# A change to a kernel

A Trainium2 kernel in raw Bass. Each change is traced through the code before it is run; then its result is given, and at the end why.

## The kernel

This version passes the check below. Parts that the changes do not touch are left out, as marked.

~~~python
from contextlib import ExitStack
import numpy as np
import concourse.bass as bass
from concourse import mybir
F32 = mybir.dt.float32
F32R = mybir.dt.float32r
BF16 = mybir.dt.bfloat16
I32 = mybir.dt.int32
U32 = mybir.dt.uint32
ALU = mybir.AluOpType
ACT = mybir.ActivationFunctionType
AX_X = mybir.AxisListType.X
P = 128
H = 256
KH = H // P
B, S = 32, 32
N = B * S
NT = N // P
HALF = N // 2
BG = P // S
SUBJ = 8
# ... lines 22 to 24 left out
CAP = max(1, int(1.25 * (N * 2 / E0)))
# ... lines 26 to 29 left out
L0, COND, SH = 0, 1, 2
# ... lines 31 to 33 left out
SLOT_TILES = N * K1 // P + E1 - 1
# ... lines 35 to 38 left out
GU_N = 2 * I_EXP
SLOT_COLS = SLOT_TILES + SLOT_TILES % 2
ROUTE_N = 2 * SLOT_COLS
NA = 4
OH_HALF = K1 // 2
# ... lines 44 to 47 left out
WMAX = max(WIDTH.values())
# ... lines 49 to 52 left out
SM_SPLIT = SM_BD + H
SM_R0 = 0
SM_R1 = SM_R0 + KH * E0
R_N = SM_R1 + KH * LOGIT1
WD_CUT = -(-K1 * NT * (SLOT_COLS + ROUTE_N) // (4 * H))
WD_EXPERTS = ((WD_CUT, E1), (0, WD_CUT))
X_TOK_AT = 6 * 2 * H
CS_ID, CS_TRI, CS_N = 0, P, 2 * P
# ... lines 61 to 67 stand in the diff
CT_TOK = CT_TILE + SLOT_COLS
CT_DUMP = CT_TOK + NT * K1
CT_P1 = CT_DUMP + SLOT_TILES
CT_N = CT_P1 + 1
W1_PIECES = NC[COND]
# ... lines 73 to 75 left out
def build(nc, d):
    with ExitStack() as ctx:
        def sb(name, shape, dt=F32):
            return ctx.enter_context(nc.sbuf_tensor(name, shape, dt))
        def sem(name):
            return ctx.enter_context(nc.semaphore(name))
        cst = sb("cst", [P, CS_N])
        cst0 = sb("cst0", [P, CI_N])
        idx_i = sb("idx_i", [P, B], I32)
        idx_f = sb("idx_f", [P, B])
        tri = sb("tri", [P, P], BF16)
        ones = sb("ones", [P, P], BF16)
        cst1 = sb("cst1", [P, CT_N])
        def sb_under(name, shape, dt):
            with nc.sbuf_tensor(name, shape, dt) as store:
# ... lines 91 to 93 left out
        w1_gu1 = sb("w1_gu1", [P, E1 * GU_N])
        oh_val_store = sb_under("oh_val_store", [P, K1 * NT * (SLOT_COLS + ROUTE_N)], BF16)
        lora_store = sb_under("lora_store", [P, E1 * 2 * H], F32R)
        w1_dn = sb("w1_dn", [P, E1 * 2 * H])
        def carve(store, sizes):
            at, parts_of = 0, []
            for n in sizes:
                parts_of.append(store[:, at:at + n])
                at += n
# ... lines 103 to 110 stand in the diff
        la_hi, small_hi, la_lo = carve(lora_store, [2 * N, SM_SPLIT, 2 * N])
        small_lo = lora_store[:, E1 * 2 * H - SM_SPLIT:]
        x_tok = x_tok.rearrange("p (t h) -> p t h", t=NT)
        la = la.rearrange("p (j n) -> p j n", j=2)
# ... lines 115 to 130 stand in the diff
        r_ex = sb("r_ex", [P, NT, E1 + 1 + K1])
        r_w = sb("r_w", [P, NT, K1])
        r_logit = sb("r_logit", [P, NT, LOGIT1])
        r_sum = sb("r_sum", [P, NT])
        r_rec = sb("r_rec", [P, NT])
# ... lines 136 to 144 left out
        sg_b = sb("sg_b", [P, N])
        multi = sb("multi", [P, NT, E1], BF16)
        r_cmp = sb("r_cmp", [P, E1, E1])
# ... lines 148 to 154 left out
        slot_i = sb("slot_i", [P, K1, NT], I32)
        place_i = sb("place_i", [P, 2, K1, NT], I32)
# ... lines 157 to 162 left out
        own = sb("own", [1, SLOT_TILES], I32)
        empty = sb("empty", [P, SLOT_TILES])
        choice = sb("choice", [P, SLOT_TILES], I32)
        y_row = sb("y_row", [P, SLOT_TILES])
        get_i = sb("get_i", [P, SLOT_TILES], I32)
        get = sb("get", [P, SLOT_TILES], I32)
        put = sb("put", [P, SLOT_TILES], U32)
        w_raw = [sb(f"w_raw{i}", [P, WMAX]) for i in range(2)]
        w_hi = [sb(f"w_hi{i}", [P, WMAX], F32R) for i in range(2)]
        w_lo = [sb(f"w_lo{i}", [P, WMAX], F32R) for i in range(2)]
        silu = [sb(f"silu{i}", [P, HALF]) for i in range(2)]
        hid = [sb(f"hid{i}", [P, HALF]) for i in range(2)]
        hid_hi = [sb(f"hid_hi{i}", [P, HALF], F32R) for i in range(2)]
        hid_lo = [sb(f"hid_lo{i}", [P, HALF], F32R) for i in range(2)]
        oh_row = oh_row_store[:].rearrange("p (r k t) -> p r k t", k=K1, t=NT)
        oh_tile, oh_val = carve(oh_val_store, [K1 * NT * SLOT_COLS, K1 * NT * ROUTE_N])
# ... lines 179 to 186 stand in the diff
        xgT_lo = [sb(f"xgT_lo{i}", [P, P], F32R) for i in range(2)]
        xgT_1 = [sb(f"xgT_1{i}", [P, P]) for i in range(2)]
        t_silu = [silu[i][:, 0:I_EXP] for i in range(2)]
        t_hid = [hid[i][:, 0:I_EXP] for i in range(2)]
        t_hidT = [sb(f"t_hidT{i}", [HALF_I, 2, P]) for i in range(2)]
        t_out = [w_raw[i][:, q * H:(q + 1) * H] for i, q in ((0, 1), (1, 0), (1, 1), (0, 0))]
        base = act_f[:].rearrange("p k n -> p (k n)").rearrange("p (t h) -> p t h", t=NT)
        late_f = xT[:].rearrange("p k n -> p (k n)")
        late_silu = [silu[0][:], silu[1][:], late_f[:, 0:HALF], late_f[:, HALF:2 * HALF]]
        late_hid = [hid[0][:], hid[1][:], late_f[:, 2 * HALF:3 * HALF], late_f[:, 3 * HALF:]]
        diags = w1_dn[:, 3 * K1 * H:3 * K1 * H + (NT - ON_PE) * K1 * P]
        own_cmp = act_f[0:1, 0, 0:SLOT_TILES * E1].rearrange("p (i e) -> p i e", e=E1)
        y_in = [v.rearrange("p (k h) -> p k h", k=K1) for v in carve(w1_gu1, [K1 * H] * 5) + carve(w1_dn, [K1 * H] * 3)]
        def bank(name):
            return ctx.enter_context(nc.psum_tensor(name, [P, 512], F32))
        Y = [[bank(f"y{m}{s}") for s in range(2)] for m in range(KH)]
# ... lines 203 to 208 stand in the diff
        xgT_ps = [GU[1][1][:, i * H:(i + 1) * H] for i in range(2)]
# ... lines 210 to 216 stand in the diff
        s_w1 = [sem(f"w1_split_landed{k}") for k in range(W1_PIECES)]
        s_w1g, s_w1d = sem("w1_whole_landed"), sem("w1_down_landed")
        s_w1h, s_w1l = sem("w1_hi_ready"), sem("w1_lo_ready")
        s_x2t, s_x2c, s_x2 = sem("x2_turned"), sem("x2_in_sbuf"), sem("x2_in_dram")
        s_ohs, s_slot, s_ids = sem("slot_onehots"), sem("slots_done"), sem("ids_ready")
# ... lines 222 to 232 left out
        s_out = sem("out_written")
        s_whi, s_whd = sem("w_hi_ready"), sem("w_hi_down_ready")
        s_wg, s_w = sem("w_gate_up_split"), sem("w_split")
        s_small = sem("small_split")
        s_g, s_u, s_d = sem("gate_done"), sem("up_done"), sem("down_done")
# ... lines 238 to 244 stand in the diff
        s_cb16 = sem("consts_ready")
        s_logit, s_lgc, s_rlg, s_exp = sem("logits_done"), sem("logits_read"), sem("shifted_ready"), sem("exp_done")
        s_oh, s_rank = sem("onehot_ready"), sem("rank_done")
        s_cmb, s_cmbT, s_cmbS = sem("comb_ready"), sem("combT_done"), sem("combT_split_in_sbuf")
        s_cmbF, s_sel, s_sprd, s_sprS = sem("combT_in_sbuf"), sem("sel_ready"), sem("comb_spread"), sem("comb_spread_sbuf")
# ... lines 250 to 255 left out
        sum_ps = [GU[0][0], GU[0][1], GU[1][0], GU[1][1]]
# ... lines 257 to 259 left out
        def half(s):
            return slice(s * HALF, (s + 1) * HALF)
# ... lines 262 to 265 left out
        def pair(st, n, s):
            return GU[s if st == L0 or isinstance(n, int) and n == 2 * C0[COND] + 1 else 0]
        def run_tiles(step):
            for i in range(SLOT_TILES):
                step(i, i % RING)
        def gu_cols(st):
            return slice(0, 2 * KIN[st] * P)
        def split_cols(q):
# ... lines 274 to 283 stand in the diff
        def tile(i):
            return bass.ds(i, 1)
        def isa(i, lo):
            return not isinstance(i, int) or i >= lo
# ... lines 288 to 290 left out
            for c in range(first, last):
                chunk(C0[st] + c, (C0[st] + c) % 2)
        def wait_pos(eng, s, v):
            if not isinstance(v, int) or v > 0:
# ... lines 295 to 303 stand in the diff
                wait_pos(sp, s_w, c - 1)
                sp.dma_start(w_raw[par][:, 0:WIDTH[st]], d["w"][st][bass.ds(c - C0[st], 1)]
                             .rearrange("a p n -> (a p) n")).then_inc(s_raw[par], 16)
            def raw_first(st):
                for c in range(C0[st], C0[st] + 2):
                    raw(st, c, c % 2)
            def combs(st, c, par):
                wait_pos(sp, s_h, 2 * c - 2)
                for e, a, b in comb_rows(c):
# ... lines 313 to 319 stand in the diff
            sp.dma_start(small, d["small"]).then_inc(s_in["small"], 16)
            for c in range(2, 4):
                raw(L0, c, c % 2)
            sp.dma_start(xT[:], d["xT"]).then_inc(s_in["xT"], 16)
            sp.wait_ge(s_cmbF, 2)
            sp.dma_start(d["scr"], combT[0:E0, :]).then_inc(s_scr, 16)
            sp.wait_ge(s_scr, 16)
# ... lines 327 to 333 left out
            sp.dma_start(cst1[:], d["cst1"]).then_inc(s_in["cst1"], 16)
            raw_first(COND)
            sp.wait_ge(s_h, 2 * NC[L0])
            def w1_piece(k):
                n = W1_EXP * GU_N
                sp.dma_start(w1_raw[:, k * n:(k + 1) * n], d["w1_gu"][:, k * n:(k + 1) * n]).then_inc(s_w1[k], 16)
                at = E1 * GU_N + k * n
                sp.dma_start(w1_gu1[:, k * n:(k + 1) * n], d["w1_gu"][:, at:at + n]).then_inc(s_w1g, 16)
# ... lines 342 to 351 left out
            sp.wait_ge(s_x2c, 4)
            sp.dma_start(d["x2"].rearrange("(t p) h -> p t h", p=P), x_tok[:]).then_inc(s_x2, 16)
            raw(SH, C0[SH] + 4, C0[SH] % 2)
            sp.wait_ge(s_bd, 2)
            sp.wait_ge(s_x2, 16)
            def w1_dn_piece(k):
                w = slice(*(e * 2 * H for e in WD_EXPERTS[k]))
                sp.dma_start(w1_dn[0:HALF_I, w], d["w1_dn"][:, w]).then_inc(s_w1d, 16)
            w1_dn_piece(0)
            sp.wait_ge(s_slot, 2)
            w1_dn_piece(1)
            c, par = C0[SH] + 5, (C0[SH] + 5) % 2
            sp.wait_ge(s_w, c - 1)
            for w in (tail_cols, dn_cols(SH)):
                sp.dma_start(w_raw[par][:, w], d["w"][SH][c - C0[SH], :, w]).then_inc(s_raw[par], 16)
            for j in range(RING):
                sp.wait_ge(s_y[j], 16 * len(range(j, SLOT_TILES, RING)))
            for t in range(NT):
                sp.dma_start(y_in[t], d["y_k"][0:N * K1].rearrange("(n k) h -> n k h", k=K1)[t * P:(t + 1) * P]
                             ).then_inc(s_fin[t], 16)
            for t in range(NT):
                sp.wait_ge(s_fadd[t], K1 + 1 if t < ON_PE else 2)
                sp.dma_start(d["out"][t * P:(t + 1) * P], base[:, t]).then_inc(s_out, 16)
# ... lines 375 to 383 stand in the diff
                    nc.gpsimd.tensor_tensor(w_lo[par][:, w], w_raw[par][:, w], w_hi[par][:, w].bitcast(F32),
                                            ALU.subtract).then_inc(split, 1)
            low(L0, 0, 0)
            low(L0, 1, 1)
            pool.wait_ge(s_in["small"], 16)
            nc.gpsimd.tensor_copy(small_hi[:], small).then_inc(s_small, 1)
            pool.wait_ge(s_small, 1)
            nc.gpsimd.tensor_tensor(small_lo[:], small, small_hi[:].bitcast(F32),
# ... lines 392 to 406 left out
            def gather(i, j):
                if i >= XG:
                    pool.wait_ge(t_xT, i - XG + 1)
                nc.gpsimd.indirect_dma_start(xg[j], None, d["x2"], bass.IndirectOffsetOnAxis(ap=get[:, i:i + 1], axis=0)
                                             ).then_inc(t_in[j], 16)
            def scatter(i, j):
                pool.wait_ge(t_put, i + 1)
                nc.gpsimd.indirect_dma_start(d["y_k"], bass.IndirectOffsetOnAxis(ap=put[:, i:i + 1], axis=0), t_out[j], None
# ... lines 415 to 426 left out
        def _(act):
            A = nc.scalar
            def round_gate_up(st, c, par):
# ... lines 430 to 432 left out
                A.activation(w_hi[par][:, w], w_raw[par][:, w], ACT.Copy).then_inc(s_whi, 1)
            def round_down(st, c, par):
                wait_pos(act, s_d, 2 * c - 2)
                w = dn_cols(st)
                A.activation(w_hi[par][:, w], w_raw[par][:, w], ACT.Copy).then_inc(s_whd, 1)
            def round_weights(st, c, par):
                round_gate_up(st, c, par)
                round_down(st, c, par)
# ... lines 441 to 452 left out
            def chunk_of(st, nxt=None):
                def chunk(c, par):
                    for s in range(2):
                        silu_of(st, 2 * c + s, s)
                        hid_high(st, 2 * c + s, s)
                        if s == (nxt == COND):
                            round_weights(st if nxt is None else nxt, c + 1, 1 - par)
                return chunk
            def units(st, first):
# ... lines 462 to 477 stand in the diff
                silu_of(L0, n, n % 2)
                if n == 1:
                    for s in range(2):
                        act.wait_ge(s_cmbS, s + 1)
# ... lines 482 to 492 left out
            for s in range(2):
                for m in range(KH):
                    act.wait_ge(s_x1, s * KH + m + 1)
                    A.activation(act_hi[:, m, half(s)], xT[:, m, half(s)], ACT.Copy).then_inc(s_acth, 1)
# ... lines 497 to 536 left out
            sized(round_weights, 1)
# ... lines 538 to 555 left out
            def step(i, j):
# ... lines 557 to 569 left out
                if isinstance(i, int) and i == 2:
# ... lines 571 to 573 left out
                    A.activation(w_hi[par][:, tail_cols], w_raw[par][:, tail_cols], ACT.Copy).then_inc(s_whi, 1)
            run_tiles(step)
            act.wait_ge(t_hd, SLOT_TILES)
            for u in range(4):
# ... lines 578 to 582 left out
                gate = GU[s][0][0:SH_TAIL if tail else P]
                A.activation(late_silu[u][rows(tail)], gate, ACT.Silu).then_inc(s_silu, 1)
                if u == 1:
                    act.wait_ge(t_dn, SLOT_TILES)
                    for t in range(ON_PE, NT):
                        for k in range(K1):
                            A.activation(diag(t, k), cst[:, CS_ID:CS_ID + P], ACT.Copy, scale=r_w[:, t, k:k + 1]).then_inc(s_diag, 1)
        @block.vector
        def _(dve):
            count = [0]
            def chain(ins):
                count[0] += 1
                ins.then_inc(s_chain, 1)
# ... lines 596 to 620 stand in the diff
            V.memset(ones[:], 1.0).then_inc(s_cb16, 1)
            dve.wait_ge(s_in["sel"], 16)
            V.tensor_copy(sel[0:CB_N], sel_raw[0:CB_N]).then_inc(s_sel, 1)
            def act_low(base, src):
                for s in range(2):
# ... lines 626 to 629 left out
            def shift(lg, ne):
                chain(V.reduce_max(r_max[:], lg, axis=AX_X))
                return V.tensor_tensor(r_lg[:, :, 0:ne], lg, r_max[:].unsqueeze(2).broadcast_to([P, NT, ne]),
                                       ALU.subtract)
            def softmax(ne, j):
                dve.wait_ge(s_exp, j)
                chain(V.reduce_sum(r_sum[:], r_ex[:, :, 0:ne], axis=AX_X))
                chain(V.reciprocal(r_rec[:], r_sum[:]))
                chain(V.tensor_tensor(r_gate[:, :, 0:ne], r_ex[:, :, 0:ne],
                                      r_rec[:].unsqueeze(2).broadcast_to([P, NT, ne]), ALU.mult))
# ... lines 640 to 649 left out
            def onehot(out, ne, k):
                iota = cst0[:, CI_IOTA:CI_IOTA + ne].unsqueeze(1).broadcast_to([P, NT, ne])
                return V.tensor_tensor(out[:, k, :, 0:ne], iota,
                                       r_idf[:, :, k].unsqueeze(2).broadcast_to([P, NT, ne]), ALU.is_equal)
# ... lines 654 to 657 left out
            def product(st, n, s, out, tail=False):
# ... lines 659 to 661 left out
                V.tensor_tensor(out[rows(tail)], silu[s][rows(tail)], up[rows(tail)], ALU.mult).then_inc(s_prod, 1)
            def weigh(st, c, par, s, src):
# ... lines 664 to 668 left out
                V.tensor_tensor(hid[s][:], src[:], comb_b[par][:, half(s)], ALU.mult).then_inc(s_h, 1)
# ... lines 670 to 674 left out
            def unit(st, c, par, s, tail=False):
                n = 2 * c + s
                product(st, n, s, prod[s] if st == L0 else hid[s], tail)
                if st == L0:
                    weigh(st, c, par, s, prod[s])
# ... lines 680 to 689 left out
            product(L0, 0, 0, prod[0])
# ... lines 691 to 693 left out
            for k in range(K0):
                ins = V.scalar_tensor_tensor(out=r_kept[:, k, :, 0:E0], in0=rank[:, k], scalar=float(CAP),
                                             in1=r_ohb[:, k], op0=ALU.is_le, op1=ALU.mult)
            chain(ins)
            for k in range(K0):
                ins = V.tensor_tensor(r_oh[:, k, :, 0:E0], r_kept[:, k, :, 0:E0],
                                      r_top[:, :, k].unsqueeze(2).broadcast_to([P, NT, E0]), ALU.mult)
# ... lines 701 to 706 left out
            product(L0, 1, 1, prod[1])
            product(L0, 2, 0, prod[2])
            product(L0, 3, 1, prod[3])
            for s in range(2):
                weigh(L0, 0, 0, s, prod[s])
# ... lines 712 to 714 left out
            for s in range(2):
                weigh(L0, 1, 1, s, prod[2 + s])
# ... lines 717 to 719 left out
            dve.wait_ge(s_in["xT"], 16)
            for s in range(2):
                dve.wait_ge(s_d, 2 * C0[COND] - 1 + s)
                for m in range(KH):
                    V.tensor_tensor(xT[:, m, half(s)], xT[:, m, half(s)], Y[m][s][:], ALU.add).then_inc(s_x1, 1)
                for m in range(KH):
                    dve.wait_ge(s_acth, 4 + s * KH + m + 1)
                    V.tensor_tensor(act_lo[:, m, half(s)], xT[:, m, half(s)], act_hi[:, m, half(s)].bitcast(F32),
                                    ALU.subtract).then_inc(s_actl, 1)
            dve.wait_ge(s_cb16, 3)
            def keep_adapter(j, s, ps):
                mask = lmask[:, s * B // 2:(s + 1) * B // 2].unsqueeze(2).broadcast_to([P, B // 2, S])
                V.tensor_tensor(la[:, j, half(s)].rearrange("p (b t) -> p b t", t=S),
                                ps[:].rearrange("p (b t) -> p b t", t=S), mask, ALU.mult).then_inc(s_lam, 1)
# ... lines 734 to 745 left out
            dve.wait_ge(s_in["cst1"], 16)
            V.tensor_copy(row_e[:], cst1[:, CT_ROW:CT_ROW + P].unsqueeze(2).broadcast_to([P, P, NT])).then_inc(s_ct, 1)
            V.tensor_copy(tile_e[:], cst1[:, CT_TILE:CT_TILE + SLOT_COLS].unsqueeze(2).broadcast_to([P, SLOT_COLS, NT])
                          ).then_inc(s_ct, 1)
            V.tensor_copy(planes[:].rearrange("p k t -> p (k t)"), cst1[:, CT_TOK:CT_TOK + NT * K1]).then_inc(s_ct, 1)
# ... lines 751 to 768 left out
            def weights_low(k, w, rounded, split):
# ... lines 770 to 772 left out
                V.tensor_tensor(w_lo[par][:, w], w_raw[par][:, w], w_hi[par][:, w].bitcast(F32),
# ... lines 774 to 788 left out
            dim = [P, K1, NT, E1]
            chain(V.tensor_tensor(r_oh[:], cst0[:, CI_IOTA:CI_IOTA + E1].unsqueeze(1).unsqueeze(1).broadcast_to(dim),
                                  r_idf[:, :, 0:K1].rearrange("p t k -> p k t").unsqueeze(3).broadcast_to(dim), ALU.is_equal))
# ... lines 792 to 794 left out
            V.tensor_tensor(r_lg[:, :, 0:E1], r_logit[:, :, 0:E1], peak.broadcast_to([P, NT, E1]), ALU.subtract)
            V.tensor_scalar(r_lg[:, :, E1], r_logit[:, :, E1], -1.0, None, ALU.mult)
            V.tensor_tensor(r_lg[:, :, E1 + 1:], r_top[:, :, 0:K1], peak.broadcast_to([P, NT, K1]),
# ... lines 798 to 800 left out
            dim = [P, E1, NT]
            chain(V.tensor_tensor(r_thr[:], count_ps.unsqueeze(2).broadcast_to(dim),
                                  cst1[:, CT_THR:CT_THR + NT].unsqueeze(1).broadcast_to(dim), ALU.is_gt))
            chain(V.reduce_sum(tiles[:], r_thr[:], axis=AX_X))
            chain(V.tensor_tensor(r_cmp[:], tiles[:].unsqueeze(1).broadcast_to([P, E1, E1]),
                                  cst1[:, CT_LT:CT_LT + E1 * E1].rearrange("p (e f) -> p e f", e=E1), ALU.mult))
            chain(V.reduce_sum(ahead[:], r_cmp[:], axis=AX_X))
            V.tensor_tensor(upto[:], ahead[:], tiles[:], ALU.add)
            chain(V.tensor_scalar(first[:], ahead[:], float(P), -1.0, ALU.mult, ALU.add))
            chain(V.tensor_tensor(slot[:], rank1_ps.rearrange("p (t e) -> p t e", t=NT),
                                  first[:].unsqueeze(1).broadcast_to([P, NT, E1]), ALU.add))
            shared_prod(0, 1)
            chain(V.tensor_tensor(r_kept[:].rearrange("p k t e -> p k (t e)"), r_oh[:].rearrange("p k t e -> p k (t e)"),
                                  slot[:].rearrange("p t e -> p (t e)").unsqueeze(1).broadcast_to([P, K1, NT * E1]),
                                  ALU.mult))
            shared_low(0, 1)
            chain(V.reduce_sum(slot_k[:], r_kept[:], axis=AX_X))
# ... lines 818 to 822 left out
            def slot_rows(h):
                ks, dim = slice(h * OH_HALF, (h + 1) * OH_HALF), [P, P, OH_HALF, NT]
                V.tensor_tensor(oh_row[:, :, ks], row_e[:].unsqueeze(2).broadcast_to(dim),
                                place[:, 0, ks].unsqueeze(1).broadcast_to(dim), ALU.is_equal)
            def slot_values(h):
                ks, dim = slice(h * OH_HALF, (h + 1) * OH_HALF), [P, SLOT_COLS, OH_HALF, NT]
                chain(V.tensor_tensor(oh_tile[:, :, ks], tile_e[:].unsqueeze(2).broadcast_to(dim),
                                      place[:, 1, ks].unsqueeze(1).broadcast_to(dim), ALU.is_equal))
                V.tensor_scalar(oh_val[:, 0, :, ks], oh_tile[:, :, ks], cst1[:, CT_P1:CT_P1 + 1], None, ALU.mult)
                V.tensor_tensor(oh_val[:, 1, :, ks], oh_tile[:, :, ks], planes[:, ks].unsqueeze(1).broadcast_to(dim),
                                ALU.mult).then_inc(s_ohs, 1)
# ... lines 834 to 843 left out
            chain(V.reduce_sum(r_sum[:], r_ex[:, :, 0:E1], axis=AX_X))
            V.reciprocal(sg[:], r_max[:]).then_inc(s_cmb, 1)
            chain(V.reciprocal(r_rec[:], r_sum[:]))
            chain(V.tensor_tensor(r_w[:], r_ex[:, :, E1 + 1:], r_rec[:].unsqueeze(2).broadcast_to([P, NT, K1]), ALU.mult))
            chain(V.reduce_sum(r_sum[:], r_w[:], axis=AX_X))
            chain(V.tensor_scalar(r_sum[:], r_sum[:], 1e-9, None, ALU.max))
            chain(V.reciprocal(r_rec[:], r_sum[:]))
            chain(V.tensor_tensor(r_w[:], r_w[:], r_rec[:].unsqueeze(2).broadcast_to([P, NT, K1]), ALU.mult))
            shared_prod(1, 1)
            dve.wait_ge(s_slot, 2)
            chain(V.reduce_sum(got[:], slot_ps.rearrange("p (j c) -> p c j", j=2)[:, 0:SLOT_TILES], axis=AX_X))
            chain(V.tensor_scalar(get_i[:], got[:], -1.0, 0.0, ALU.add, ALU.max))
            V.tensor_scalar(get[:], get_i[:], N - 1, None, ALU.bitwise_and).then_inc(t_get, 1)
            shared_low(1, 1)
            chain(V.scalar_tensor_tensor(out=empty[:], in0=got[:], scalar=0.0, in1=cst1[:, CT_DUMP:CT_DUMP + SLOT_TILES],
                                         op0=ALU.is_equal, op1=ALU.mult))
            chain(V.tensor_scalar(choice[:], get_i[:], N.bit_length() - 1, None, ALU.arith_shift_right))
            chain(V.scalar_tensor_tensor(out=y_row[:], in0=get[:], scalar=float(K1), in1=choice[:], op0=ALU.mult, op1=ALU.add))
            V.tensor_tensor(put[:], y_row[:], empty[:], ALU.add)
            gate_up_low(3)
            dim = [1, SLOT_TILES, E1]
            V.tensor_tensor(own_cmp, cst1[0:1, CT_TILE:CT_TILE + SLOT_TILES].unsqueeze(2).broadcast_to(dim),
                            upto[0:1, :].unsqueeze(1).broadcast_to(dim), ALU.is_ge).then_inc(s_own, 1)
            shared_prod(2, 0)
            dve.wait_ge(s_own, 1)
            chain(V.reduce_sum(own_f[:], own_cmp, axis=AX_X))
# ... lines 870 to 886 left out
            def gate_shared(s):
                dve.wait_ge(s_sgb, 2)
                dve.wait_ge(s_d, 2 * (C0[SH] + NA) - 1 + s)
                for m in range(KH):
                    V.tensor_tensor(gated[s][:, m], Y[m][s][:], sg_b[:, half(s)], ALU.mult).then_inc(s_gated, 1)
            def add_x1(s):
                dve.wait_ge(s_gated, KH * (s + 1))
                for m in range(KH):
                    V.tensor_tensor(xT[:, m, half(s)], xT[:, m, half(s)], gated[s][:, m], ALU.add).then_inc(s_res, 1)
            gate_shared(0)
            def hidden(i, par):
# ... lines 898 to 900 left out
                V.tensor_tensor(t_hid[par], t_silu[par], gu_ps[par][:, I_EXP:GU_N], ALU.mult).then_inc(t_hd, 1)
# ... lines 902 to 930 left out
            def late_product(u):
# ... lines 932 to 934 left out
                up = GU[s][0 if tail else 1]
                V.tensor_tensor(late_hid[u][rows(tail)], late_silu[u][rows(tail)], up[rows(tail)], ALU.mult).then_inc(s_prod, 1)
            def add_choice(t, k):
# ... lines 938 to 941 left out
                V.scalar_tensor_tensor(out=base[:, t], in0=y_in[t][:, k], scalar=r_w[:, t, k:k + 1], in1=base[:, t],
                                       op0=ALU.mult, op1=ALU.add).then_inc(s_fadd[t], 1)
# ... lines 944 to 947 left out
            def add_shared(t):
# ... lines 949 to 952 left out
                V.scalar_tensor_tensor(out=base[:, t], in0=Y[q // 2][s][:, (q % 2) * H:(q % 2 + 1) * H], scalar=sg[:, t:t + 1],
                                       in1=base[:, t], op0=ALU.mult, op1=ALU.add).then_inc(s_fadd[t], 1)
            dve.wait_ge(t_hT, SLOT_TILES)
            def add_sum(t):
                dve.wait_ge(s_ysum, t - ON_PE + 1)
                dve.wait_ge(s_fadd[t], 1)
                V.tensor_tensor(base[:, t], base[:, t], sum_ps[t - ON_PE][:, 0:H], ALU.add).then_inc(s_fadd[t], 1)
# ... lines 960 to 969 left out
        def _(pe):
            T = nc.tensor
            def mm3(out, w, x, start, stop):
                T.matmul(out, w[0], x[0], start=start, stop=False)
                T.matmul(out, w[0], x[1], start=False, stop=False)
                return T.matmul(out, w[1], x[0], start=False, stop=stop)
            def parts(t, *ix):
# ... lines 977 to 990 stand in the diff
                    if t % 4 == 0:
                        pe.wait_ge(s_actf, done + (t // 4 + 1) * KH)
                    for k in range(KH):
                        last = T.matmul(ps[:, t * ne:(t + 1) * ne], act_f[:, k, t * P:(t + 1) * P],
                                        routers[:, off + k * ne:off + (k + 1) * ne], start=k == 0, stop=k == KH - 1)
                last.then_inc(s_logit, 1)
            eye = cst[:, CS_ID:CS_ID + P]
            def comb_transposed():
                pe.wait_ge(s_cmb, 1)
                for t in range(NT):
                    ins = T.transpose(combT_ps[t // 4][0:CB_N, (t % 4) * P:(t % 4 + 1) * P], comb[:, t], eye)
                    if t % 4 == 3:
                        ins.then_inc(s_cmbT, 1)
            def comb_spread():
                pe.wait_ge(s_sel, 1)
                for c in range(SPREAD):
                    for s in range(2):
# ... lines 1008 to 1010 left out
                        T.matmul(Y[c][s][:], sel[0:CB_N, c * P:(c + 1) * P], combT_r[0:CB_N, half(s)], start=True,
                                 stop=True).then_inc(s_sprd, 1)
            def ranks():
# ... lines 1014 to 1017 left out
                T.matmul(rank_ps[:, 0:total], tri[:], oh, start=True, stop=False)
                for b in range(1, K0 * NT):
                    last = T.matmul(rank_ps[:, b * E0:total], ones[:], oh[:, 0:total - b * E0], start=False,
                                    stop=b == K0 * NT - 1)
                last.then_inc(s_rank, 1)
            def gate_up(st, c, par, s, lora=False, between=None, tail=False):
# ... lines 1024 to 1031 left out
                if tail:
                    for k in range(K):
                        last = mm3(GU[0][s][:], parts((w_hi[par], w_lo[par]), A, slice(k * P, (k + 1) * P)),
# ... lines 1035 to 1037 left out
                for j, done in ((0, s_g), (1, s_u)):
# ... lines 1039 to 1042 left out
                    for k in range(K):
# ... lines 1044 to 1047 left out
                        last = mm3(pair(st, n, s)[j][:], parts((w_hi[par], w_lo[par]), A, slice(off, off + P)),
                                   x, k == 0, k == K - 1)
                    last.then_inc(done, 1)
            def down(st, c, par, s, start=False, stop=False, tail=False):
# ... lines 1052 to 1057 left out
                for m in order:
# ... lines 1059 to 1062 left out
                    last = mm3((Y[m][s] if m < KH else HA[s])[:], parts((w_hi[par], w_lo[par]), rows(tail), slice(off, off + P)),
# ... lines 1064 to 1102 left out
            for s in range(2):
                for j in range(2):
                    for k in range(KH):
# ... lines 1106 to 1108 left out
                        last = mm3(Y[j][s][:], parts(SMALL, A, slice(off, off + P)), parts(ACTV, A, k, half(s)),
# ... lines 1110 to 1118 left out
            for s in range(2):
                pe.wait_ge(s_lal, 4 + s + 1)
                for m in range(KH):
                    off = SM_BD + m * P
                    last = mm3(Y[m][s][:], parts(SMALL, A, slice(off, off + P)), parts(LA, A, 0, half(s)), False, True)
                last.then_inc(s_bd, 1)
            def ranks1():
# ... lines 1126 to 1128 left out
                T.matmul(rank1_ps, tri[:], oh, start=True, stop=False)
                for b in range(1, NT):
                    T.matmul(rank1_ps[:, b * E1:total], ones[:], oh[:, 0:total - b * E1], start=False,
                             stop=b == NT - 1)
                for b in range(NT):
                    last = T.matmul(count_ps, ones[:], oh[:, b * E1:(b + 1) * E1], start=b == 0, stop=b == NT - 1)
                last.then_inc(s_rank, 1)
            def spread_gate(s):
# ... lines 1137 to 1140 left out
                for t in range(NT // 2):
                    q = s * NT // 2 + t
                    last = T.matmul(turn_ps[:, t * P:(t + 1) * P], sg[:, q:q + 1].broadcast_to([P, P]), eye, start=True, stop=True)
                last.then_inc(s_sgp, 1)
            def slots(h):
                pe.wait_ge(s_ohs, h + 1)
                for k in range(h * OH_HALF, (h + 1) * OH_HALF):
                    for t in range(NT):
                        last = T.matmul(slot_ps, oh_row[:, :, k, t], oh_val[:, :, :, k, t], start=k == 0 and t == 0,
                                        stop=k == K1 - 1 and t == NT - 1)
                last.then_inc(s_slot, 1)
            def turn_x2(b):
                if b:
                    pe.wait_ge(s_x2c, b)
                for t in range(2 * b, 2 * b + 2):
                    for m in range(KH):
                        last = T.transpose(turn_ps[:, (t % 2) * H + m * P:(t % 2) * H + (m + 1) * P],
                                           act_f[:, m, t * P:(t + 1) * P], eye)
                last.then_inc(s_x2t, 1)
            def turn_in(i, j):
# ... lines 1161 to 1165 left out
                for k in range(KH):
                    last = T.transpose(xgT_ps[par][:, k * P:(k + 1) * P], xg[j][:, k * P:(k + 1) * P], eye)
# ... lines 1168 to 1201 left out
            def tile_gate_up(i, par, e):
# ... lines 1203 to 1205 left out
                w_hi, w_lo = (w[:, bass.ds(e * GU_N, GU_N)] for w in (w1_hi, w1_lo))
                T.matmul(gu_ps[par], xgT_hi[par][:], w_hi, start=True, stop=False)
                T.matmul(gu_ps[par], xgT_hi[par][:], w_lo, start=False, stop=False)
                pe.wait_ge(t_xTs, i + 1)
                T.matmul(gu_ps[par], xgT_1[par][:], w1_gu1[:, bass.ds(e * GU_N, GU_N)], start=False, stop=False)
                pe.wait_ge(t_xl, i + 1)
                T.matmul(gu_ps[par], xgT_lo[par][:], w_hi, start=False, stop=True).then_inc(t_gu, 1)
            def turn_hidden(i, par):
# ... lines 1214 to 1216 left out
                for k in range(2):
                    last = T.transpose(hidT_ps[par][:, k * P:(k + 1) * P], t_hid[par][:, k * HALF_I:(k + 1) * HALF_I], eye)
                last.then_inc(t_hT, 1)
            def tile_down(i, par, e):
# ... lines 1221 to 1223 left out
                for k in range(2):
                    last = T.matmul(out_ps[par], t_hidT[par][:, k], w1_dn[0:HALF_I, bass.ds((e * 2 + k) * H, H)],
# ... lines 1226 to 1229 left out
            def turn_base(s):
                pe.wait_ge(s_res, KH * (s + 1))
                for t in range(4):
                    for m in range(KH):
                        last = T.transpose(Y[t // 2][s][:, (t % 2) * H + m * P:(t % 2) * H + (m + 1) * P],
                                           xT[:, m, (4 * s + t) * P:(4 * s + t + 1) * P], eye)
# ... lines 1236 to 1270 left out
            def late_gate_up(s):
                k4 = c + NA
                pe.wait_ge(s_wg, k4 + 1)
                for j, done in ((0, s_g), (1, s_u)):
                    for k in range(KH):
                        off = (j * KH + k) * P
                        ins = mm3(GU[s][j][:], parts((w_hi[k4 % 2], w_lo[k4 % 2]), A, slice(off, off + P)),
                                  parts(ACTV, A, k, half(s)), k == 0, k == KH - 1)
                    ins.then_inc(done, 1)
            def late_tail(s):
# ... lines 1281 to 1283 left out
                for k in range(KH):
                    ins = mm3(GU[s][0][:], parts((w_hi[k5 % 2], w_lo[k5 % 2]), A, slice(k * P, (k + 1) * P)),
                              parts(ACTV, A, k, half(s)), k == 0, k == KH - 1)
                ins.then_inc(s_u, 1)
            def late_down(q, s, tail):
                par, u = (c + q) % 2, 2 * (q - NA) + s
                pe.wait_ge(s_prod, 2 * (c + NA) + u + 1)
                for t in range(NT // 2):
                    ins = T.matmul(Y[t // 2][s][:, (t % 2) * H:(t % 2 + 1) * H],
                                   late_hid[u][rows(tail), t * P:(t + 1) * P], w_raw[par][rows(tail), dn_cols(SH)],
# ... lines 1294 to 1305 left out
            for t in range(ON_PE, NT):
                pe.wait_ge(s_diag, (t - ON_PE + 1) * K1)
                pe.wait_ge(s_fin[t], 16)
                for k in range(K1):
                    ins = T.matmul(sum_ps[t - ON_PE][:, 0:H], diag(t, k), y_in[t][:, k], start=k == 0, stop=k == K1 - 1)
                ins.then_inc(s_ysum, 1)
def chunks(gate, up, down):
    k, i = gate.shape
    n = i // P
    def cols(w):
        return w.reshape(k // P, P, n, P).transpose(2, 1, 0, 3).reshape(n, P, k)
    return np.ascontiguousarray(np.concatenate([cols(gate), cols(up), down.reshape(n, P, -1)], axis=2))
def on_partitions(w):
    return w.reshape(KH, P, -1).transpose(1, 0, 2)
def kernel(**inputs):
    import concourse.bacc as bacc
    from concourse.bass_utils import run_bass_kernel_spmd as run
    a = {k: np.asarray(v) for k, v in inputs.items()}
    x = a["x"].reshape(N, H)
    flat = lambda w: w.transpose(1, 0, 2).reshape(w.shape[1], -1)
    w0 = chunks(a["L0_ffn_Wg"].reshape(-1, H).T, a["L0_ffn_Wu"].reshape(-1, H).T,
                a["L0_ffn_Wd"].transpose(0, 2, 1).reshape(-1, H))
    lo_b = lambda w: w.reshape(SUBJ * RANK, -1)
    wc = chunks(np.concatenate([a["L1_cond_Wg"], lo_b(a["L1_cond_Bg"])]),
                np.concatenate([a["L1_cond_Wu"], lo_b(a["L1_cond_Bu"])]),
                np.concatenate([a["L1_cond_Wd"], flat(a["L1_cond_Ad"])], axis=1))
# ... lines 1332 to 1334 left out
    rest = np.zeros((1, P, WIDTH[SH]), np.float32)
    rest[0, :, 0:KH * P] = on_partitions(np.concatenate([sh[0][:, full:], sh[1][:, full:]], axis=1)).reshape(P, -1)
    rest[0, P - SH_TAIL:, 2 * KH * P:] = sh[2][full:]
    ws = np.concatenate([ws, rest])
    w1_gu = np.concatenate([a["L1_ffn_w_gate"], a["L1_ffn_w_up"]], axis=2)
    w1_gu = w1_gu.reshape(E1, KH, P, GU_N).transpose(2, 1, 0, 3).reshape(P, -1)
    w1_dn = a["L1_ffn_w_down"].reshape(E1, 2, HALF_I, H).transpose(2, 0, 1, 3).reshape(HALF_I, -1)
    la = np.stack([on_partitions(flat(a["L1_cond_Ag"])), on_partitions(flat(a["L1_cond_Au"]))], axis=2)
    small = np.concatenate([
        la.reshape(P, -1), lo_b(a["L1_cond_Bd"])], axis=1)
    routers = np.concatenate([
        on_partitions(a["L0_ffn_Wr"].T).reshape(P, -1),
        on_partitions(np.concatenate([a["L1_ffn_router_w"].T, a["L1_ffn_sh_gate_w"], np.zeros((H, 1), np.float32)],
                                     axis=1)).reshape(P, -1)], axis=1)
    cst = np.zeros((P, CS_N), np.float32)
    cst[:, CS_ID:CS_ID + P] = np.eye(P)
    cst[:, CS_TRI:CS_TRI + P] = np.triu(np.ones((P, P)))
    cst0 = np.zeros((P, CI_N), np.float32)
# ... lines 1353 to 1358 stand in the diff
    cst1[:, CT_ROW:CT_ROW + P] = np.arange(P)
    cst1[:, CT_TILE:CT_TILE + SLOT_COLS] = np.arange(SLOT_COLS)
    cst1[:, CT_TOK:CT_TOK + NT * K1] = P * np.arange(NT * K1)
    cst1[:, CT_P1] = np.arange(P) + 1
    cst1[:, CT_DUMP:CT_DUMP + SLOT_TILES] = N * K1 + np.arange(P)[:, None] + P * (np.arange(SLOT_TILES) % RING)
    sel = np.zeros((CB_N, SPREAD * P), np.float32)
    for r in range(SPREAD * P):
# ... lines 1366 to 1373 stand in the diff
    arrays = {k: np.ascontiguousarray(v) for k, v in arrays.items()}
    nc = bacc.Bacc("TRN2", target_bir_lowering=False, num_devices=1)
    d = {k: nc.dram_tensor("in_" + k, v.shape, mybir.dt.from_np(v.dtype), kind="ExternalInput").ap()
         for k, v in arrays.items()}
    d["w"] = {L0: d["w0"], COND: d["wc"], SH: d["ws"]}
    d["scr"] = nc.dram_tensor("scr", (E0, N), F32, kind="Internal").ap()
    d["x2"] = nc.dram_tensor("x2", (N, H), F32, kind="Internal").ap()
    d["y_k"] = nc.dram_tensor("y_k", (N * K1 + RING * P, H), F32, kind="Internal").ap()
    d["out"] = nc.dram_tensor("out", (N, H), F32, kind="ExternalOutput").ap()
    build(nc, d)
    r = run(nc, [{"in_" + k: v for k, v in arrays.items()}], core_ids=[0])
    return r.results[0]["out"].reshape(B, S, H)
~~~

## The check

Each version is built for the chip and then run in the instruction-level simulator with its race detector on. The run must end, and the outputs must be finite and agree with the reference within bounds. A version can fail by a data race, a semaphore race, a deadlock, NaN or inf, wrong values, a read of memory that it has not written, or a refusal by the build. The simulator fills memory that was never written with NaN and refuses most reads of bytes that still belong to an earlier tile. The race detector takes semaphore waits and drains, with what follows from them, as order. Queue order serves between TensorE's matmuls and transposes, except in the row-tile case below; on another engine it does not order a compute instruction's write after an earlier compute instruction's read, whatever the distance. It also counts as data races, when nothing orders them, two engines on one PSUM bank and 32-partition quadrant, reads included; two matmuls from different row tiles of one tiling mode into one bank and quadrant; and two Pool instructions in which different Q7 cores both read or both write the same 16 partitions, the cores being counted from each operand's start partition. A wait on an engine's compute instruction covers its earlier compute instructions. Most reads of SBUF or PSUM bytes last written under another tensor's name are refused, padding included.

## Change 1, to the kernel above

~~~diff
--- before.py
+++ after.py
@@ -61,7 +61,10 @@
 CB_F, CB_HI, CB_LO, CB_N = 0, E0, 2 * E0, 3 * E0
 SPREAD = 2
 CI_IOTA, CI_BLK, CI_AD = 0, E1, E1 + BG
-CI_N = CI_AD + 4
+CI_SUB = CI_AD + 1
+CI_EYE = CI_AD + 4
+CI_W = CI_EYE + S
+CI_N = CI_W + 2 * S
 CT_LT, CT_THR = 0, E1 * E1
 CT_ROW = CT_THR + NT
 CT_TILE = CT_ROW + P
@@ -103,8 +106,8 @@
             return parts_of
         comb_b0, comb_b1, combT, small, sel_raw = carve(w1_raw, [N, N, N, SM_SPLIT, SPREAD * P])
         _, sel, combT_r = carve(w1_lo, [3 * N + SM_SPLIT + SPREAD * P, SPREAD * P, N])
-        wsel8, wblk, *prod = carve(w1_gu1, [NT * S * SUBJ, NT * P] + [HALF] * 4)
-        wsel8 = wsel8.rearrange("p (t d j) -> p t d j", t=NT, d=S)
+        pick, wblk, *prod = carve(w1_gu1, [2 * N, NT * P] + [HALF] * 4)
+        pick = pick.rearrange("p (q b c) -> p q b c", q=2, c=S)
         wblk = wblk.rearrange("p (t b d) -> p t b d", t=NT, b=BG)
         comb_b = [comb_b0, comb_b1]
         x_tok, la = carve(w1_dn[:, X_TOK_AT:], [NT * H, 2 * N])
@@ -115,16 +118,12 @@
         w1_hi = sb("w1_hi", [P, E1 * GU_N], F32R)
         la_hi, la_lo = (v.rearrange("p (j n) -> p j n", j=2) for v in (la_hi, la_lo))
         routers = sb("routers", [P, R_N])
-        wsub = sb("wsub", [P, SUBJ, S])
         xT = sb("xT", [P, KH, N])
         oh_row_store = sb_under("oh_row_store", [P, K1 * NT * P], BF16)
         act_f = sb("act_f", [P, KH, N])
         act_hi = sb("act_hi", [P, KH, N], F32R)
         act_lo = sb("act_lo", [P, KH, N], F32R)
-        idx_ti = sb("idx_ti", [P, NT], I32)
-        idx_t = sb("idx_t", [P, NT])
-        subj_oh = sb("subj_oh", [P, NT, SUBJ])
-        wsel = sb("wsel", [P, NT, S])
+        subj = sb("subj", [P, 2, B])
         lmask = sb("lmask", [P, B])
         r_max = sb("r_max", [P, NT])
         r_lg = sb("r_lg", [P, NT, E1 + 1 + K1])
@@ -179,8 +178,8 @@
         oh_tile = oh_tile.rearrange("p (c k t) -> p c k t", k=K1, t=NT)
         oh_val = oh_val.rearrange("p (j c k t) -> p j c k t", j=2, k=K1, t=NT)
         wide = slice(WIDTH[SH], WIDTH[SH] + H)
-        xg = carve(sb("xg", [P, 2 * H]), [H] * 2) + [w[i][:, wide] for w in (w_raw, w_hi, w_lo) for i in range(2)]
-        xg += [wsel[:].rearrange("p t d -> p (t d)"), wsub[:].rearrange("p s d -> p (s d)"), r_cmp[:].rearrange("p e f -> p (e f)")]
+        xg = carve(sb("xg", [P, 4 * H]), [H] * 4) + [w[i][:, wide] for w in (w_raw, w_hi, w_lo) for i in range(2)]
+        xg += [r_cmp[:].rearrange("p e f -> p (e f)")]
         xg += carve(r_oh[:].rearrange("p k t e -> p (k t e)"), [H] * 2) + carve(r_kept[:].rearrange("p k t e -> p (k t e)"), [H] * 2)
         xg = [v.bitcast(F32) for v in xg] + [row_e[:, 0:P // 2].rearrange("p r t -> p (r t)").bitcast(F32)]
         xgT_hi = [sb(f"xgT_hi{i}", [P, P], F32R) for i in range(2)]
@@ -203,6 +202,7 @@
         GU = [[bank(f"gu{s}{j}") for j in range(2)] for s in range(2)]
         HA = GU[1]
         logit_ps, rank_ps, combT_ps = GU[1][0], Y[0][1], Y[1]
+        pick_ps = GU[0][0][:, 0:NT * S].rearrange("p (t d) -> p t d", t=NT)
         ROUTE, turn_ps = GU[1]
         at = np.cumsum([0, NT * LOGIT1, NT * E1, E1, ROUTE_N])
         logit1_ps, rank1_ps, count_ps, slot_ps = (ROUTE[:, a:b] for a, b in zip(at[:-1].tolist(), at[1:].tolist()))
@@ -210,7 +210,7 @@
         gu_ps = [GU[0][i][:, 0:GU_N] for i in range(2)]
         hidT_ps = [GU[1][0][0:HALF_I, i * H:(i + 1) * H] for i in range(2)]
         out_ps = [Y[0][i][:, 0:H] for i in range(2)]
-        s_in = {k: sem("in_" + k) for k in ("cst", "idx", "small", "wsub", "xtok0", "xtok1", "xT", "cst0", "cst1", "routers", "idx_t", "sel")}
+        s_in = {k: sem("in_" + k) for k in ("cst", "idx", "small", "xtok0", "xtok1", "xT", "cst0", "cst1", "routers", "sel")}
         s_raw = [sem(f"raw_landed{i}") for i in range(2)]
         s_comb = [sem(f"comb_landed{i}") for i in range(2)]
         s_scr = sem("scratch_written")
@@ -238,7 +238,7 @@
         s_silu, s_prod, s_h = sem("silu_done"), sem("prod_done"), sem("hid_done")
         s_hh, s_hl = sem("hid_hi_done"), sem("hid_lo_done")
         s_chain = sem("dve_chain")
-        s_soh, s_ws8 = sem("subjects_ready"), sem("half_selected")
+        s_soh, s_pick, s_ws8 = sem("subjects_ready"), sem("rows_to_pick_ready"), sem("subject_weights_picked")
         s_blk, s_xc = sem("wblk_ready"), sem("cond0_done")
         s_x1 = sem("x1_ready")
         s_actf, s_acth, s_actl = sem("act_f_ready"), sem("act_hi_ready"), sem("act_lo_ready")
@@ -274,10 +274,6 @@
             return slice(q * SPLIT_EXP * GU_N, (q + 1) * SPLIT_EXP * GU_N)
         def dn_cols(st):
             return slice(2 * KIN[st] * P, WIDTH[st])
-        def select_subject(eng, t):
-            dim = [P, t.stop - t.start, S, SUBJ]
-            return eng.tensor_tensor(wsel8[:, t], wsub[:].rearrange("p s d -> p d s").unsqueeze(1).broadcast_to(dim),
-                                     subj_oh[:, t].unsqueeze(2).broadcast_to(dim), ALU.mult)
         tail_cols = slice(0, KH * P)
         def rows(tail):
             return slice(SH_TAIL if tail else 0, P)
@@ -295,9 +291,8 @@
                 eng.wait_ge(s, v)
         @block.sync
         def _(sp):
-            sp.dma_start(idx_ti[:], d["idx_t"]).then_inc(s_in["idx_t"], 16)
+            sp.dma_start(idx_i[:], d["idx"].broadcast_to([P, B])).then_inc(s_in["idx"], 16)
             sp.dma_start(cst0[:], d["cst0"]).then_inc(s_in["cst0"], 16)
-            sp.dma_start(wsub[:], d["wsub"]).then_inc(s_in["wsub"], 16)
             sp.dma_start(x_tok[:, 0:NT // 2], d["x_tok"][:, 0:NT // 2]).then_inc(s_in["xtok0"], 16)
             sp.dma_start(x_tok[:, NT // 2:], d["x_tok"][:, NT // 2:]).then_inc(s_in["xtok1"], 16)
             def raw(st, c, par):
@@ -313,7 +308,6 @@
                     sp.dma_start(comb_b[par][a:b], d["scr"][e:e + 1, :].unsqueeze(1).broadcast_to([1, b - a, N])
                                  ).then_inc(s_comb[par], 16)
             raw_first(L0)
-            sp.dma_start(idx_i[:], d["idx"].broadcast_to([P, B])).then_inc(s_in["idx"], 16)
             sp.dma_start(cst[:], d["cst"]).then_inc(s_in["cst"], 16)
             sp.dma_start(routers[:], d["routers"]).then_inc(s_in["routers"], 16)
             sp.dma_start(sel_raw[0:CB_N], d["sel"]).then_inc(s_in["sel"], 16)
@@ -375,9 +369,6 @@
             sp.wait_ge(s_out, 16 * NT)
         @block.gpsimd
         def _(pool):
-            pool.wait_ge(s_in["wsub"], 16)
-            pool.wait_ge(s_soh, 1)
-            select_subject(nc.gpsimd, slice(NT // 2, NT)).then_inc(s_ws8, 1)
             def low(st, c, par):
                 for rounded, split, w in ((s_whi, s_wg, gu_cols(st)), (s_whd, s_w, dn_cols(st))):
                     pool.wait_ge(rounded, c + 1)
@@ -462,16 +453,17 @@
                 run_chunks(st, first, NC[st] - 1, chunk_of(st))
                 c = C0[st] + NC[st] - 1
                 chunk_of(st, st + 1)(c, c % 2)
-            round_weights(L0, 0, 0)
-            round_weights(L0, 1, 1)
             for s in range(2):
                 act.wait_ge(s_xc, s + 1)
                 for m in range(KH):
                     A.activation(act_f[:, m, half(s)], Y[m][s][:], ACT.Copy).then_inc(s_actf, 1)
+                if s == 0:
+                    round_weights(L0, 0, 0)
             for s in range(2):
                 for m in range(KH):
                     act.wait_ge(s_actf, s * KH + m + 1)
                     A.activation(act_hi[:, m, half(s)], act_f[:, m, half(s)], ACT.Copy).then_inc(s_acth, 1)
+            round_weights(L0, 1, 1)
             act.wait_ge(s_rlg, 1)
             A.activation(r_ex[:, :, 0:E0], r_lg[:, :, 0:E0], ACT.Exp).then_inc(s_exp, 1)
             for n in range(4):
@@ -596,25 +588,29 @@
                 dve.wait_ge(s_chain, count[0])
             V = nc.vector
             blkm = cst0[:, CI_BLK:CI_BLK + BG]
-            dve.wait_ge(s_in["idx_t"], 16)
-            chain(V.tensor_copy(idx_t[:], idx_ti[:]))
-            dve.wait_ge(s_in["cst0"], 16)
-            V.tensor_tensor(subj_oh[:], cst0[:, CI_IOTA:CI_IOTA + SUBJ].unsqueeze(1).broadcast_to([P, NT, SUBJ]),
-                            idx_t[:].unsqueeze(2).broadcast_to([P, NT, SUBJ]), ALU.is_equal).then_inc(s_soh, 1)
-            dve.wait_ge(s_soh, 1)
-            dve.wait_ge(s_in["wsub"], 16)
-            for q in range(4):
-                t = slice(q * NT // 4, (q + 1) * NT // 4)
-                if q < 2:
-                    chain(select_subject(V, t))
-                else:
-                    dve.wait_ge(s_ws8, 1)
-                chain(V.reduce_sum(wsel[:, t], wsel8[:, t], axis=AX_X))
-                dim = [P, NT // 4, BG, S]
-                V.tensor_tensor(wblk[:, t], wsel[:, t].unsqueeze(2).broadcast_to(dim),
-                                blkm.unsqueeze(1).unsqueeze(3).broadcast_to(dim), ALU.mult).then_inc(s_blk, 1)
             dve.wait_ge(s_in["idx"], 16)
             chain(V.tensor_copy(idx_f[:], idx_i[:]))
+            dve.wait_ge(s_in["cst0"], 16)
+            for q in range(2):
+                V.tensor_scalar(subj[:, q], idx_f[:], cst0[:, CI_SUB + q:CI_SUB + q + 1], None, ALU.is_equal).then_inc(s_soh, 1)
+            dve.wait_ge(s_soh, 2)
+            def rows_to_pick(g):
+                b, dim = slice(2 * BG * g, 2 * BG * (g + 1)), [P, 2, 2 * BG, S]
+                V.tensor_tensor(pick[:, :, b], subj[:, :, b].unsqueeze(3).broadcast_to(dim),
+                                cst0[:, CI_EYE:CI_EYE + S].unsqueeze(1).unsqueeze(1).broadcast_to(dim), ALU.mult).then_inc(s_pick, 1)
+            def on_blocks(g):
+                dve.wait_ge(s_ws8, g + 1)
+                t, dim = slice(2 * g, 2 * g + 2), [P, 2, BG, S]
+                V.tensor_tensor(wblk[:, t], pick_ps[:, t].unsqueeze(2).broadcast_to(dim),
+                                blkm.unsqueeze(1).unsqueeze(3).broadcast_to(dim), ALU.mult).then_inc(s_blk, 1)
+            rows_to_pick(0)
+            rows_to_pick(1)
+            on_blocks(0)
+            rows_to_pick(2)
+            on_blocks(1)
+            rows_to_pick(3)
+            on_blocks(2)
+            on_blocks(3)
             V.tensor_scalar(lmask[:], idx_f[:], cst0[:, CI_AD:CI_AD + 1], None, ALU.is_equal).then_inc(s_cb16, 1)
             dve.wait_ge(s_in["cst"], 16)
             V.tensor_copy(tri[:], cst[:, CS_TRI:CS_TRI + P]).then_inc(s_cb16, 1)
@@ -977,14 +973,33 @@
                 return tuple(a[ix] for a in t)
             ACTV, SMALL, LA = (act_hi, act_lo), (small_hi, small_lo), (la_hi, la_lo)
             A = slice(None)
-            for s in range(2):
-                pe.wait_ge(s_in[f"xtok{s}"], 16)
-                for t in range(s * NT // 2, (s + 1) * NT // 2):
-                    pe.wait_ge(s_blk, t // 2 + 1)
+            def pick_weights(g):
+                pe.wait_ge(s_pick, g + 1)
+                for t in range(2 * g, 2 * g + 2):
+                    for q in range(2):
+                        last = T.matmul(pick_ps[:, t], pick[:, q, t * BG:(t + 1) * BG].rearrange("p b c -> p (b c)"),
+                                        cst0[:, CI_W + q * S:CI_W + (q + 1) * S], start=q == 0, stop=q == 1)
+                last.then_inc(s_ws8, 1)
+            def condition(g):
+                s = g // 2
+                if g % 2 == 0:
+                    pe.wait_ge(s_in[f"xtok{s}"], 16)
+                pe.wait_ge(s_blk, g + 1)
+                for t in range(2 * g, 2 * g + 2):
                     for m in range(KH):
                         last = T.matmul(Y[m][s][:, (t % 4) * P:(t % 4 + 1) * P], x_tok[:, t, m * P:(m + 1) * P],
                                         wblk[:, t].rearrange("p b d -> p (b d)"), start=True, stop=True)
-                last.then_inc(s_xc, 1)
+                if g % 2:
+                    last.then_inc(s_xc, 1)
+            pe.wait_ge(s_in["cst0"], 16)
+            pick_weights(0)
+            pick_weights(1)
+            condition(0)
+            pick_weights(2)
+            condition(1)
+            pick_weights(3)
+            condition(2)
+            condition(3)
             def logits(ps, done, off, ne):
                 pe.wait_ge(s_in["routers"], 16)
                 for t in range(NT):
@@ -1353,6 +1368,10 @@
     cst0[:, CI_IOTA:CI_IOTA + E1] = np.arange(E1)
     cst0[np.arange(P), CI_BLK + np.arange(P) // S] = 1
     cst0[:, CI_AD] = np.arange(P) // RANK
+    for q in range(2):
+        cst0[:, CI_SUB + q] = np.arange(P) // S + q * SUBJ // 2
+    cst0[np.arange(P), CI_EYE + np.arange(P) % S] = 1
+    cst0[:, CI_W:CI_W + 2 * S] = a["L0_cond_weights"].reshape(2, P, S).transpose(1, 0, 2).reshape(P, 2 * S)
     cst1 = np.zeros((P, CT_N), np.float32)
     cst1[:, CT_LT:CT_LT + E1 * E1] = np.tril(np.ones((E1, E1)), -1).reshape(-1)
     cst1[:, CT_THR:CT_THR + NT] = P * np.arange(NT)
@@ -1366,8 +1385,7 @@
         sel[[CB_HI + r // I_EXP, CB_LO + r // I_EXP], r] = 1
     arrays = {
         "sel": sel, "cst0": cst0, "cst1": cst1, "w1_gu": w1_gu, "w1_dn": w1_dn, "cst": cst, "idx": a["itok_B_0_7"].reshape(1, B),
-        "idx_t": np.repeat(a["itok_B_0_7"].reshape(NT, BG), S, axis=1).T, "small": small, "routers": routers,
-        "wsub": np.tile(a["L0_cond_weights"].transpose(1, 0, 2), (BG, 1, 1)),
+        "small": small, "routers": routers,
         "x_tok": x.reshape(NT, P, H).transpose(1, 0, 2), "xT": on_partitions(x.T), "w0": w0, "wc": wc,
         "ws": ws,
     }
~~~

### Trace

1. The hunks, in order.
- Constants: `CI_SUB = CI_AD + 1`, `CI_EYE = CI_AD + 4`, `CI_W = CI_EYE + 32`; `cst0` grows by 96 columns.
- `w1_gu1` carve: `pick` (2048 columns, `[P, 2, 32, 32]`) replaces `wsel8` (8·32·8 = 2048).
- `wsub`, `idx_ti`, `idx_t`, `subj_oh`, `wsel` go; `subj [P, 2, 32]` comes.
- `xg` grows to 4·H; the two borrowed views go.
- `pick_ps` = bank `GU[0][0]`, columns 0:256, tile t at columns 32t:32t+32.
- Semaphores: `wsub`, `idx_t` go; `s_pick` comes; `s_soh`, `s_ws8` change meaning.
- `select_subject` goes.
- SP: the `idx` load moves to the front.
- Pool: the opening block goes.
- ACT: both `round_weights` calls move later.
- DVE: `subj`, `rows_to_pick`, `on_blocks`.
- PE: `pick_weights`, `condition`.
- Host: new `cst0` columns; two inputs go.

2. Space and carve. `pick` has the size of `wsel8`, so `wblk` and `prod` keep their offsets. Removed per partition: 1024 + 1024 + 32 + 32 + 256 = 2368 bytes. Added: `xg` 2048, `subj` 256, `cst0` 384 = 2688 bytes. Growth is 320 bytes; the total cannot be formed from the printed lines. The `xg` list held 2 + 6 + 3 + 4 + 1 = 16 views and now holds 4 + 6 + 1 + 4 + 1 = 16, each H wide.

3. Values. Partition p = 32j + r. `subj[p, q, b]` = 1 where `idx[b] == j + 4q`; `np.arange(P) // S + q * SUBJ // 2` gives j + 0 and j + 4, since `q * SUBJ // 2` is 4 for q = 1. `pick[p, q, b, c]` = `subj[p, q, b]`·(c == r). The weight columns are `W.reshape(2, P, S)`, so row p of part q is `W[4q + j, r, :]`. The matmul for tile t has lhsT columns (b', c), b = 4t + b', and sums over p and q to `W[idx[4t + b'], c, d]` on partition 32b' + c. The old `wsel[p, t, d]` was `W[idx_t[p, t], p % 32, d]` with `idx_t[p, t] = idx[4t + p // 32]`. The two agree. Columns `CI_AD + 1` and `CI_AD + 2` were spare in the old `CI_AD + 4` width. Both operands are fp32 SBUF, K = 128, M = 128, N = 32, and each output is one weight plus zeros.

4. First reads on DVE. `idx_f` is written after the `s_in["idx"]` wait and chained; `cst0` is read after `s_in["cst0"]`; `subj` is read after `dve.wait_ge(s_soh, 2)`. `rows_to_pick(g)` writes batches 8g:8g+8, and `pick_weights(g)` reads batches 4t:4t+4 for t = 2g, 2g+1, the same range, after `pe.wait_ge(s_pick, g + 1)`. The `lmask` line still finds `idx_f` written. Every read here has a writer and a wait.

5. Accumulation in `pick_ps`. For each t, q = 0 has `start=True` and q = 1 adds on the same columns before the next group opens. The Trainium skill, PSUM — Partial Sum Buffer, states that the first matmul of a group clears the written-bits of the bank but leaves the data. Finished tiles therefore keep their values for `on_blocks`.

6. Semaphore values and cycles. `s_pick` has DVE as its only incrementer (1 to 4), `s_ws8` only PE (1 to 4), `s_blk` only DVE (1 to 4), `s_xc` 1 after `condition(1)` and 2 after `condition(3)`.
- DVE: rows(0), rows(1), blocks(0) needs `s_ws8` 1, rows(2), blocks(1) needs 2, rows(3), blocks(2) needs 3, blocks(3) needs 4.
- PE: pick(0) needs `s_pick` 1, pick(1) needs 2, cond(0) needs `s_blk` 1, pick(2) needs `s_pick` 3, cond(1) needs `s_blk` 2, pick(3) needs `s_pick` 4, cond(2) needs 3, cond(3) needs 4.
Running these in turn, every wait is met by an increment issued earlier on the other queue without a cycle. No deadlock arises among these lines.

7. Does DVE read bank `GU[0][0]` while PE writes it? All of `pick_ps` lies in that one bank, on all 128 partitions, so every access touches all four quadrants. The same PSUM page warns that two engines on one bank and quadrant collide even at disjoint columns, and that guarding goes by bank, not by address. The check counts such a pair as a data race.
- `on_blocks(0)` reads columns 0:64 after `dve.wait_ge(s_ws8, 1)`, which covers pick(0) only.
- pick(1) writes columns 64:128 after `pe.wait_ge(s_pick, 2)`. That increment comes from rows(1), which precedes `on_blocks(0)` on DVE, so it says nothing of the read having finished.
- No wait puts pick(1) before `on_blocks(0)` either: that would need `s_ws8` 2, which DVE awaits only at `on_blocks(1)`.
The pair pick(1) and `on_blocks(0)` is unordered in both directions on one bank. PE issues pick(1) straight after pick(0), just as `s_ws8` reaches 1 and releases the DVE read.

8. The later groups. pick(2) follows `pe.wait_ge(s_blk, 1)` in cond(0), so it is after `on_blocks(0)`. Against `on_blocks(1)` it has only `s_pick` 3, from rows(2), issued before that read; `on_blocks(1)` waits for `s_ws8` 2 only. That pair is open too. pick(3) follows `s_blk` 2 and `s_pick` 4, neither of which covers `on_blocks(2)`, whose wait is `s_ws8` 3: a third open pair. `on_blocks(3)` waits for `s_ws8` 4, after the last write to the bank by `pick_weights`, and is closed.

9. `condition`. `wblk[:, t]` is read after `s_blk` g + 1, `x_tok` half s after its load wait at even g. The outputs go to `Y[m][s]`; ACT reads `Y[m][0]` at `s_xc` 1 while cond(2) and cond(3) write `Y[m][1]`, different banks. cond(3) waits for `s_blk` 4, so later PE writes to `GU[0][0]` come after the last `on_blocks` read.

10. Removed blocks. Pool loses its waits on `wsub` and `s_soh`; its next work, `low`, waits on `rounded` for itself. The old PE waits on `xtok` and `s_blk` reappear in `condition`. PE gains the `cst0` wait for its new operand.

11. ACT reorder. `round_weights(L0, 0, 0)` now follows the `s_xc` 1 copies, and `round_weights(L0, 1, 1)` precedes the `s_rlg` wait; c = 0 still increments `s_whi` and `s_whd` before c = 1. `round_down` waits for `s_d` at 2c − 2, at most 0, so it is skipped. The printed DVE and PE lines that produce `s_xc` need nothing from the rounded weights. The waits inside `round_gate_up` and the PE order after `logits` are left out.

12. Weighing. Values, carve, counts and semaphore values close. The unordered PE write and DVE read on bank `GU[0][0]` in step 7 follow from the waits alone, so they hold on every schedule, and they come at the very start of the kernel, with two more pairs of the same kind in step 8. The forecast is a data race, a PSUM bank conflict between `pick_weights(1)` and `on_blocks(0)`.

Verdict before the run: it fails with a data race (chance of passing: 4 in 100).

### Result

The version failed with a data race.

~~~text
PsumBankConflict: PSUM bank conflict (core 0): DVE READ(gu00) and the earlier PE WRITE(gu00) both use PSUM bank 4, partitions 0-31, and nothing orders them: the earlier instruction is PE instruction #8 and engine DVE is only synchronized with PE instructions through #4.
Prior Instruction I-2714 :  PE Matmult out=[dt.float32@gu00_set+96:[[512, 128], [1, 32]]] in=[dt.float32@cst0_set+88:[[120, 128], [1, 32]], dt.float32@w1_gu1_set+1408:[[5632, 128], [1, 128]]] start_tensor_calc=False stop_tensor_calc=True tile_size=(128, 128) tile_position=(0, 0)  update:S[subject_weights_picked]++1
Current Instruction I-1506 : DVE TensorTensor wait:S[subject_weights_picked]>=1 out=[dt.float32@w1_gu1_set+2048:[[5632, 128], [1, 256]]] in=[dt.float32@gu00_set:[[512, 128], [32, 2], [0, 4], [1, 32]], dt.float32@cst0_set+16:[[120, 128], [0, 2], [1, 4], [0, 32]]] op=AluOpType.mult  update:S[wblk_ready]++1
~~~

## Trying a fix

Step 7 found it: PE #8, writing `gu00` +96, is the last matmul of `pick_weights(1)`; the DVE read is `on_blocks(0)`, synchronized only through #4, the end of `pick_weights(0)`. Both use bank 4. Giving each group its own `GU` bank also mends step 8's pairs.

~~~diff
--- before.py
+++ after.py
@@ -203,5 +203,5 @@
         HA = GU[1]
         logit_ps, rank_ps, combT_ps = GU[1][0], Y[0][1], Y[1]
-        pick_ps = GU[0][0][:, 0:NT * S].rearrange("p (t d) -> p t d", t=NT)
+        pick_ps = [GU[g // 2][g % 2][:, 0:2 * S].rearrange("p (t d) -> p t d", t=2) for g in range(4)]
         ROUTE, turn_ps = GU[1]
         at = np.cumsum([0, NT * LOGIT1, NT * E1, E1, ROUTE_N])
@@ -602,5 +602,5 @@
                 dve.wait_ge(s_ws8, g + 1)
                 t, dim = slice(2 * g, 2 * g + 2), [P, 2, BG, S]
-                V.tensor_tensor(wblk[:, t], pick_ps[:, t].unsqueeze(2).broadcast_to(dim),
+                V.tensor_tensor(wblk[:, t], pick_ps[g].unsqueeze(2).broadcast_to(dim),
                                 blkm.unsqueeze(1).unsqueeze(3).broadcast_to(dim), ALU.mult).then_inc(s_blk, 1)
             rows_to_pick(0)
@@ -978,5 +978,5 @@
                 for t in range(2 * g, 2 * g + 2):
                     for q in range(2):
-                        last = T.matmul(pick_ps[:, t], pick[:, q, t * BG:(t + 1) * BG].rearrange("p b c -> p (b c)"),
+                        last = T.matmul(pick_ps[g][:, t % 2], pick[:, q, t * BG:(t + 1) * BG].rearrange("p b c -> p (b c)"),
                                         cst0[:, CI_W + q * S:CI_W + (q + 1) * S], start=q == 0, stop=q == 1)
                 last.then_inc(s_ws8, 1)
~~~

Each `on_blocks(g)` now reads a bank whose last write is covered by `s_ws8` g + 1, while other groups write elsewhere. `condition` uses only `Y`, and `condition(3)` waits for `s_blk` 4 before later PE work reuses `GU`. No allocation or semaphore count changes. The remaining risk is a second fault behind the first, in the moved `round_weights` calls or the enlarged `xg`, whose left-out waits cannot be checked. A pass is likely. Chance of passing: 86 in 100.

The patched version passed the check.

The pass confirms, in the simulator, that one `GU` bank per group cures the fault: the reads in `on_blocks(g)` no longer share a bank with a concurrent group's matmuls. The patched version was not run on a chip. No order is added and no part of the change is given up; the price is that the picked weights occupy four banks instead of one until `on_blocks` has read them. No run tested the groups separately.

## Why change 1 failed

The deciding rule stands in the Trainium skill, PSUM — Partial Sum Buffer: two engines may not access one bank and 32-partition quadrant at once, even at disjoint columns. Before the change the subject weights were selected by DVE and Pool in SBUF, through `wsel8` and `wsel`, so this stage had no VectorE read of PSUM to collide.

By that page a run on a chip would go wrong whenever the accesses overlap in time: a collision error is raised, and the reader mostly gets wrong data (not run).

The trace in hindsight. Step 7 decided it and holds: it named the pair and the cause that the run reported. Step 8's two further pairs were never reported by a run; the patched version removes them as well, since each group has its own bank.

Step 2's "each H wide" rested on the left-out `E1`, which `cst0_set+16` in the message shows to be 16 (`CI_BLK` is `E1`), and on the left-out dtype of `row_e`. The version built, which settles the space doubt of step 2. The patched version keeps the selection arithmetic and the ACT reorder, and its pass bears out steps 3 and 11 in the simulator.

To carry over. When a change lets two engines work through slices of one PSUM bank, as TensorE's writes and VectorE's reads do here, check each access of one engine against those of the other by bank and quadrant, not by column. One of the two must wait for the other, or they must sit in different banks or quadrants.
